# Key-factor building moved three steps later into the third pass, with factor loads reordered, one more pass unrolled, and block-3 query preparation and sync/Pool issue order shifted

A Trainium2 kernel in raw Bass, reviewed for correctness before it was run.

## The reference

~~~python
import numpy as np
import jax
import jax.numpy as jnp
def _softmax(x, axis=-1):
    return jax.nn.softmax(x, axis=axis)
def _gelu(x):
    return jax.nn.gelu(x, approximate=True)
def _silu(x):
    return jax.nn.silu(x)
def _sigmoid(x):
    return jax.nn.sigmoid(x)
def _layernorm(x, axis=-1, eps=1e-05):
    m = jnp.mean(x, axis=axis, keepdims=True)
    v = jnp.var(x, axis=axis, keepdims=True)
    return (x - m) / jnp.sqrt(v + eps)
def _scatter_add(tgt, idx, src, axis=0):
    return tgt.at[idx].add(src)
def _segment_sum(src, seg, n):
    return jax.ops.segment_sum(src, seg, n)
kernel_name = 'mk_adj_preln_d1_adj_r2_b2a7dd'
def setup_inputs(seed: int=0):
    np.random.seed(seed)
    _w = jnp.asarray
    def _rec_inputs():
        import jax
        import jax.numpy as jnp
        _gk = jax.random.key(seed)
        x = 7.22e-05 + 1 * jax.random.normal(jax.random.fold_in(_gk, 1), (4096, 512), jnp.float32)
        _a = jax.random.bernoulli(jax.random.fold_in(_gk, 2), 0.00195312, (4096, 4096))
        _a = jnp.logical_or(_a, jnp.swapaxes(_a, -1, -2))
        _a = jnp.logical_or(_a, jnp.eye(4096, dtype=bool))
        _af = _a.astype(jnp.float32)
        adj = _af
        return (x, adj)
    x, adj = _rec_inputs()
    def _L0_gnn_setup():
        import jax, jax.numpy as jnp
        import numpy as np
        N = 4096
        D = 512
        key = jax.random.key(seed)
        ks = jax.random.split(key, 13)
        w_scale = 1.0 / np.sqrt(D)
        inp = {'query': jax.random.normal(ks[0], (N, D), dtype=jnp.float32), 'key': jax.random.normal(ks[1], (N, D), dtype=jnp.float32), 'value': jax.random.normal(ks[2], (N, D), dtype=jnp.float32), 'adj_matrix': jax.random.randint(ks[3], (N, N), 0, 2).astype(jnp.float32), 'Wq': jax.random.normal(ks[4], (D, D), dtype=jnp.float32) * w_scale, 'bq': jax.random.normal(ks[5], (D,), dtype=jnp.float32) * 0.01, 'Wk': jax.random.normal(ks[6], (D, D), dtype=jnp.float32) * w_scale, 'bk': jax.random.normal(ks[7], (D,), dtype=jnp.float32) * 0.01, 'Wv': jax.random.normal(ks[8], (D, D), dtype=jnp.float32) * w_scale, 'bv': jax.random.normal(ks[9], (D,), dtype=jnp.float32) * 0.01, 'Wm': jax.random.normal(ks[10], (D, D), dtype=jnp.float32) * w_scale, 'bm': jax.random.normal(ks[11], (D,), dtype=jnp.float32) * 0.01}
        return inp
    _L0_gnn_all = _L0_gnn_setup()
    _L0_gnn_in = {k: v for k, v in _L0_gnn_all.items() if k in ('key', 'value', 'Wq', 'bq', 'Wk', 'bk', 'Wv', 'bv', 'Wm', 'bm')}
    del _L0_gnn_all
    return {'x': x, 'adj': adj, 'L0_gnn_key': _L0_gnn_in['key'], 'L0_gnn_value': _L0_gnn_in['value'], 'L0_gnn_Wq': _L0_gnn_in['Wq'], 'L0_gnn_bq': _L0_gnn_in['bq'], 'L0_gnn_Wk': _L0_gnn_in['Wk'], 'L0_gnn_bk': _L0_gnn_in['bk'], 'L0_gnn_Wv': _L0_gnn_in['Wv'], 'L0_gnn_bv': _L0_gnn_in['bv'], 'L0_gnn_Wm': _L0_gnn_in['Wm'], 'L0_gnn_bm': _L0_gnn_in['bm']}
def reference(x, adj, L0_gnn_key, L0_gnn_value, L0_gnn_Wq, L0_gnn_bq, L0_gnn_Wk, L0_gnn_bk, L0_gnn_Wv, L0_gnn_bv, L0_gnn_Wm, L0_gnn_bm):
    import jax
    import jax.numpy as jnp
    def _L0_gnn_ref(query, key, value, adj_matrix, Wq, bq, Wk, bk, Wv, bv, Wm, bm):
        import jax, jax.numpy as jnp
        import numpy as np
        N = 4096
        D = 512
        q = query @ Wq.T + bq
        k = key @ Wk.T + bk
        v = value @ Wv.T + bv
        scale = q.shape[0] ** 0.5
        scores = jnp.einsum('nd,md->nm', q, k) / scale
        adj_scores = scores * adj_matrix
        adj_scores = jnp.where(jnp.abs(adj_scores) < 1e-05, -1000000000.0, adj_scores)
        prob = jax.nn.softmax(adj_scores, axis=-1)
        x = jnp.einsum('nm,md->nd', prob, v)
        return x @ Wm.T + bm
    h = jnp.maximum(_layernorm(x, axis=-1), 0.0)
    x = x + _L0_gnn_ref(h, L0_gnn_key, L0_gnn_value, adj, L0_gnn_Wq, L0_gnn_bq, L0_gnn_Wk, L0_gnn_bk, L0_gnn_Wv, L0_gnn_bv, L0_gnn_Wm, L0_gnn_bm)
    return x
_drawn_inputs = setup_inputs
def setup_inputs(seed=0):
    import zlib
    import numpy as np
    out = dict(_drawn_inputs(seed))
    spreads = {}
    factors = {'L0_gnn_bq': 64.0, 'L0_gnn_bk': 64.0, 'L0_gnn_bv': 6.089, 'L0_gnn_bm': 5.69}
    for name, (base, spread) in spreads.items():
        noise = np.random.default_rng([zlib.crc32(name.encode()), seed]).standard_normal(out[name].shape)
        drawn = base * np.exp(spread * noise) if base else spread * noise
        out[name] = jnp.asarray(drawn.astype(out[name].dtype))
    for name, factor in factors.items():
        out[name] = (out[name] * factor).astype(out[name].dtype)
    return out
~~~

## The kernel before

This version passed the check below.

Parts that the change does not touch are left out, as marked.

~~~python
import concourse.bass as bass
from concourse import mybir
from contextlib import ExitStack
def adjacency_attention(nc, x, adj, key, value, Wq, bq, Wk, bk, Wv, bv, Wm, bm, out):
    fp32 = mybir.dt.float32
    fp16 = mybir.dt.float16
    bf16 = mybir.dt.bfloat16
    i32 = mybir.dt.int32
    ALU = mybir.AluOpType
    ACT = mybir.ActivationFunctionType
    X = mybir.AxisListType.X
    ABSMAX = bass.bass_isa.ReduceOp.absmax
    P = 128
    N, D = x.shape
    M = key.shape[0]
    ND = D // P
    CW = 512
    CM = CW // P
    NC = M // CW
    NB = N // P
    STEPS = NB * NC
    PASS = 2 * NC
    NPASS = STEPS // PASS
    LAG_P = 9
    LAG_V = 11
    NPAIR = NC // 2
    ADJ_SLOTS = 2
    EPS = 1e-5
    ROOT = float(N) ** 0.5
    TOP = 8192.0
    TOPQ = TOP / 2
    PSCALE = 16384.0
    EXPONENT = 0x7F800000
    assert ROOT == 64.0 and NC == 8 and N % (2 * P) == 0 and M % CW == 0 and D == 4 * P
    ctx = ExitStack()
    with ctx:
        def sb(name, shape, dt=fp32):
            return ctx.enter_context(nc.sbuf_tensor(name, shape, dt))
        def sem(name):
            return ctx.enter_context(nc.semaphore(name))
# ... lines 41 to 57 left out
        EARLY = {"bqc": ND, "bkc": ND, "bvc": ND, "ksum": NC, "vsum": NC + 2, "wmax": 5, "wpart": 2 * ND, "bdot": ND + 1}
        SMALL = {"ast": 7, "vb": 8, "bn": 6, "mv": 2, "rstd": 3, "qst": 6, "qfirst": 6, "rsum": 3}
# ... lines 60 to 70 left out
        FACTORS = ["B11", "B21", "B22", "T1", "T2", "T3", "T4"]
        kt = nc.dram_tensor("key_factors", [len(FACTORS), P, 4 * CW], fp16, kind="Internal")
# ... lines 73 to 81 left out
        def bank(name):
            return ctx.enter_context(nc.psum_tensor(name, [P, 512], fp32))
        S = [bank("S0"), bank("S1")]
        R = ctx.enter_context(nc.psum_tensor("R", [P, 4, 512], fp32))
        W, O, M0 = [R[:, 0, :], bank("W1")], [R[:, 1, :], R[:, 2, :]], R[:, 3, :]
        M1 = bank("M1")
        z0, z1 = Zbuf[:, 0, :], Zbuf[:, 1, :]
        def weight(z, at):
            return z[:, at:at + ND * D].rearrange("p (k d) -> p k d", k=ND)
        Wq_sb, Wk_sb = weight(z0, 0), weight(z0, ND * D)
# ... lines 92 to 99 left out
        FIRST_KEYS, ADJ_TURN = 2, 5
        FILLS = ["A"] * ND
# ... lines 102 to 104 left out
        RING = [W[0], O[0], O[1], M0]
        ROUND = {0: [W[0], O[0], O[1], S[0]], 1: [W[0], O[0], O[1], S[0]], 2: [W[0], O[0], O[1], S[1]]}
        B_BANKS = [M1, W[0], O[1], M0]
# ... lines 108 to 122 left out
        V_SQUARES = [0, 0, 0, 1, 2, 3, 4, 6, 10]
        V_TILES = [0] * 10 + [4 * n for n in range(1, 9)]
        def v_tiles(s, half):
            if not (isinstance(s.t, int) and s.t < len(V_TILES) - 1):
                return range(0)
            a, b = V_TILES[s.t], V_TILES[s.t + 1]
            middle = (a + b + 1) // 2
            return range(a, middle) if half == 0 else range(middle, b)
        HS = 512.0
        def k_stage(g):
            return Kbuf[:, g * 2048:(g + 1) * 2048].rearrange("p (j d) -> p j d", j=CM)
        def k_pair(g, half, s, n=1):
            at = (g * 2 + half) * ND * CW + s * CW
            return Kbuf[:, :].bitcast(fp16)[:, at:at + n * CW]
        V_PARTS = [(g * CM, CM) for g in range(NC - 1)] + [(M // P - 4, 2), (M // P - 2, 1), (M // P - 1, 1)]
        WM_STEP, SUM_STEP, BIAS_STEP, B_STEPS, B_OUT = 6, 7, 10, {7: 0, 8: 1, 9: 2, 10: 3}, (10, 11)
        VB_LARGEST, VB_SCALES = 8, 9
        V_LOADS = [(2,), (3,), (4, 5), (6, 7, 8, 9)]
# ... lines 141 to 144 left out
        def v_pair(j, half):
            at = (2 * j + half) * D
            return Vbuf[:, :].bitcast(fp16)[:, at:at + D]
        FIRST_ORDER, SECOND_ORDER = [0, 1, 2, 3, 4, 5, 7, 6], [6, 7, 0, 1, 2, 3, 4, 5]
        ONE, TWO = 7, 6
        def group_at(i, j):
            if isinstance(i, int) and i + j // PASS <= 0:
                return j % NC
            return (FIRST_ORDER if j % PASS < NC else SECOND_ORDER)[j % NC]
        def tile_of(i, j):
            g = group_at(i, j)
            return Zbuf[:, j // NC % 2, g * CW:(g + 1) * CW]
        def ring(q, h, s):
            at = (NC - 2) * 2 * ND * CW + (q * 4 + h * 2 + s) * CW
            return Kbuf[:, :].bitcast(fp16)[:, at:at + CW]
        def ring_slot(q):
            at = (NC - 2) * 2 * ND * CW + q * 4 * CW
            return Kbuf[:, :].bitcast(fp16)[:, at:at + 4 * CW]
        SUM_U, SUM_W = Zbuf[:, 1, ONE * CW:(ONE + 1) * CW], Zbuf[:, 1, TWO * CW:(TWO + 1) * CW]
        FULL_1, FULL_2 = Zbuf[:, 1, TWO * CW:(TWO + 1) * CW], Zbuf[:, 1, ONE * CW:(ONE + 1) * CW]
        mixes = Zbuf[:, 0, (NC - 2) * CW:NC * CW]
        qS = Zbuf[:, 1, 0:2 * CW].bitcast(fp16).rearrange("p (h s n) -> p h s n", h=2, s=2 * ND)
        UNIT = NC - 2
        XF = W[0]
        CHAIN = {"T1": 3, "T2": 2, "T4": 2, "T3": 3}
        PIECES = [(t, s) for s in range(2) for t in CHAIN]
        def chain_before(m):
            return sum(CHAIN[t] for t, _ in PIECES[:m])
        def top_bank(what):
            return {"A": W[1], "VB": O[0]}.get(what, M1)
        def blk(ap, s):
            return ap[:, s * P:(s + 1) * P]
        w_in = [sem(f"w_in{k}") for k in range(ND)]
        m_in, wv_in, bm_in = sem("m_in"), sem("wv_in"), sem("bm_in")
        b_in = sem("b_in")
        k_in = [sem(f"k_in{g}") for g in range(NC)]
        v_in = [sem(f"v_in{g}") for g in range(len(V_PARTS))]
        x_in = sem("x_in")
        x2_in = sem("x2_in")
# ... lines 184 to 241 left out
        pv_done = sem("pv_done")
        split_seen, slot_seen = sem("split_seen"), sem("slot_seen")
        rsum_ready = sem("rsum_ready")
        outp_done = sem("outp_done")
        xr_ready = sem("xr_ready")
        res_ready = sem("res_ready")
        kb_stored, kt_stored = sem("kb_stored"), sem("kt_stored")
        kr_in = [sem(f"kr_in{q}") for q in range(4)]
        x_step, kt_hi, kt_lo = sem("x_step"), sem("kt_hi"), sem("kt_lo")
        s_steps, s_made, s_hi, s_ready = sem("s_steps"), sem("s_made"), sem("s_hi"), sem("s_ready")
        unit_mm, p1_ready, mixed, y_ready = sem("unit_mm"), sem("p1_ready"), sem("mixed"), sem("y_ready")
        Q_SMALL = 5
        TOPS = {"A": 1, "K0": 2, "K1": 3, "K2": 4, "K3": 5, "VB": 6}
        KPAIRS = {"K0": (0, 1), "K1": (1, 2), "K2": (2, 3), "K3": (3, 4)}
        def wait(eng, s, v):
            if not (isinstance(v, int) and v <= 0):
                eng.wait_ge(s, v)
        class Step:
            def __init__(self, i, j):
                self.t, self.j, self.c, self.p = PASS * i + j, j, j % NC, (j // NC) % 2
                self.b = 2 * i + j // NC
                fixed = isinstance(i, int)
                t, b = (self.t, self.b) if fixed else (PASS + j, 2 + j // NC)
                late = fixed and i > 0
                self.has_scores = not late or t < STEPS
                self.has_max = t >= 1 and (not late or t - 1 < STEPS)
                self.has_P = t >= LAG_P and (not late or t - LAG_P < STEPS)
                self.has_V = t >= LAG_V and (not late or t - LAG_V < STEPS)
                self.i = i
                if fixed and self.t < NC:
                    self.pb, self.pc = 1, self.t - 1
                elif fixed and self.t < NC + 5:
                    self.pb, self.pc = 2, self.t - NC
                elif self.c >= 5:
                    self.pb, self.pc = self.b + 2, self.c - 5
                else:
                    self.pb, self.pc = self.b + 1, self.c + 3
                self.n = self.pb + 1
                self.has_prep = not late or self.pb < NB
                self.has_next = not late or b + 1 < NB
                self.has_exp = b >= 1 and (not late or b - 1 < NB)
                self.has_out = b >= 2 and (not late or b - 2 < NB)
                self.more_adj = not late or t + ADJ_SLOTS < STEPS
                self.more_x = not late or self.pb + 1 < NB
                self.pair = NPAIR * 2 * i + (j - LAG_P) // 2
                self.p_turn = PASS // 2 * i + (j - LAG_P + 1) // 2
                self.p_before = PASS // 2 * i + (j - LAG_P) // 2
                self.v_turn = PASS // 2 * i + (j - LAG_V) // 2
                self.splits_q = self.pc == 4
                self.g = group_at(i, j)
                self.in_slot = NC * (j // NC) + self.g if fixed and i == 1 else j
                self.strassen = self.has_scores and (not fixed or i >= 2)
                self.unit = j - UNIT if self.strassen and UNIT <= j < UNIT + 4 else None
                self.unit_before = 3 * (i - 2)
                self.making = j if fixed and i == 1 else j - PASS if fixed and i == 0 else None
                self.adj_n = (PASS // ADJ_SLOTS) * i + j // ADJ_SLOTS
        def by_pool(j):
            return j % 4 == 3 and j > 3
        def in_pairs(eng, j):
            n = sum(by_pool(k) == by_pool(j) for k in range(j + 1))
            eng.wait_ge(v_ready2 if by_pool(j) else v_ready, n)
        LAST = LAG_V + 5
        SECOND_ROW = 9
        def second(s):
            u = s.j - LAG_P
            return u % 2 == 1 and not (isinstance(s.t, int) and s.t - LAG_P < SECOND_ROW)
        def spare(u):
            return isinstance(u, int) and u >= STEPS - NC and u // 2 % 2 == 0
# ... lines 310 to 314 left out
            return pT[:, turn, :, :, :]
        def landed(eng, u, turn, before):
            if spare(u):
                wait(eng, pT_spare[turn], 16 * (spares(u) + before))
            else:
                wait(eng, pT_in[turn], 16 * (u // 2 - spares(u) + before))
        def last_out(s):
            return isinstance(s.t, int) and s.b - 2 == NB - 1
        def rows_p(s):
            if spare(s.t - LAG_P):
                return qT[:, (s.j - LAG_P) % 2, :, :, :].rearrange("p h s n -> p h (s n)")
            return osb[:, :].bitcast(fp16).rearrange("p (h n) -> p h n", h=2) if second(s) else ph[:, :, :]
        FIRST = 2
        def run(engine, step):
            for i in range(FIRST):
                for j in range(PASS):
                    step(Step(i, j))
            with engine.Fori(FIRST, NPASS - 1) as i:
                for j in range(PASS):
                    step(Step(i, j))
            for j in range(PASS):
                step(Step(NPASS - 1, j))
            for j in range(LAST):
                step(Step(NPASS, j))
        block = ctx.enter_context(nc.Block())
        @block.sync
        def _(sp):
# ... lines 342 to 346 left out
            wqv, wkv = [w.rearrange("(p k) d -> p k d", k=ND) for w in (Wq, Wk)]
            for k in range(ND):
                sp.dma_start(Wq_sb[:, k, :], wqv[:, k, :]).then_inc(w_in[k], 16)
                sp.dma_start(Wk_sb[:, k, :], wkv[:, k, :]).then_inc(w_in[k], 16)
            sp.dma_start(xq[:, :], x[0:P, :]).then_inc(x_in, 16)
            for g in range(NC):
                if g == ADJ_TURN:
                    for t in range(ADJ_SLOTS):
                        load_adj(0, t, t)
                sp.dma_start(k_stage(g), kv[g, :, :, :]).then_inc(k_in[g], 16)
            def load_factor(what, q):
                sp.dma_start(ring_slot(q), kt[FACTORS.index(what), :, :]).then_inc(kr_in[q], 16)
            def load_values(parts):
                for g in parts:
                    j, m = V_PARTS[g]
                    sp.dma_start(v_stage(j, m).rearrange("p (j d) -> p j d", j=m), vv[:, j:j + m, :]).then_inc(v_in[g], 16)
            sp.dma_start(Wm_sb, Wm.rearrange("(k p) d -> p k d", p=P)).then_inc(m_in, 16)
            sp.dma_start(Wv_sb, Wv.rearrange("(p k) d -> p k d", k=ND)).then_inc(wv_in, 16)
            load_values([0, 1])
            sp.wait_ge(dot_done, 1)
            sp.dma_start(xq[:, :], x[P:2 * P, :]).then_inc(x_in, 16)
            sp.dma_start(obias[:, :], bm.partition_broadcast(P)).then_inc(bm_in, 16)
            def step(s):
                if s.unit == 0:
                    wait(sp, unit_mm, s.unit_before + 1)
                    load_factor("B22", 0)
                    wait(sp, unit_mm, s.unit_before + 2)
                    load_factor("T3", 1)
                if s.unit == 1:
                    wait(sp, scores_done, s.t)
                    load_factor("T4", 2)
                if s.has_scores and s.more_adj:
                    wait(sp, z1_ready, s.t + 1)
                    sp.sem_inc(slot_seen, 1)
                    load_adj(s.b + (s.c + ADJ_SLOTS) // NC, group_at(s.i, s.j + ADJ_SLOTS), s.j % ADJ_SLOTS)
                rows = row[:, :, :].rearrange("p h d -> p (h d)")
                if s.pc == 2 and s.has_prep:
                    wait(sp, h_split, s.n - 1)
                    sp.sem_inc(split_seen, 1)
                    wait(sp, outp_done, s.n - 4)
                    sp.sem_inc(slot_seen, 1)
                    sp.dma_start_transpose(ho[:, :, :, :].rearrange("p h s n -> p (h s) n"), rows).then_inc(h_in, 16)
                if s.has_P:
                    u = s.j - LAG_P
                    wait(sp, p_lo, s.t - LAG_P + 1)
                    sp.sem_inc(split_seen, 1)
                    turn = s.t - LAG_P
                    if not isinstance(s.t, int) or turn < STEPS - NC:
                        wait(sp, pv_done, s.t - LAG_P - 1)
                    elif turn >= STEPS - NC + 2:
                        wait(sp, pv_done, turn - 3)
                    sp.sem_inc(slot_seen, 1)
                    sp.dma_start_transpose(slot_of(turn, u % 2).rearrange("p h m n -> p (h m) n"),
                                           rows_p(s).rearrange("p h n -> p (h n)"))\
                        .then_inc(pT_spare[u % 2] if spare(turn) else pT_in[u % 2], 16)
                if s.c == 4 and s.has_out and not last_out(s):
                    wait(sp, o_split, s.b - 1)
                    sp.sem_inc(split_seen, 1)
                    if s.has_next:
                        wait(sp, qp_done, s.b + 2)
                        sp.sem_inc(slot_seen, 1)
                    sp.dma_start_transpose(ho[:, :, :, :].rearrange("p h s n -> p (h s) n"), rows).then_inc(o_in, 16)
                if s.splits_q and s.has_prep:
                    wait(sp, q_split, s.n - 1)
                    sp.sem_inc(split_seen, 1)
                    wait(sp, scores_done, NC * (s.n - 2))
                    sp.sem_inc(slot_seen, 1)
                    sp.dma_start_transpose(qT[:, 1 - s.p, :, :, :].rearrange("p h s n -> p (h s) n"), rows).then_inc(q_in, 16)
                    if s.more_x:
                        sp.dma_start(xq[:, :], x[bass.ds((s.pb + 1) * P, P), :]).then_inc(x_in, 16)
                first_out = isinstance(s.t, int) and s.b == 2
                if s.c == first_out and s.has_out:
                    o = s.b - 2
                    if first_out:
                        in_pairs(sp, M // P - 2)
                    wait(sp, stored, 16 * o)
                    sp.dma_start(xr[:, :], x[bass.ds(o * P, P), :]).then_inc(x2_in, 16)
                if isinstance(s.t, int) and s.t < len(V_LOADS):
                    load_values(V_LOADS[s.t])
                if s.making is not None:
                    if 0 <= s.making < 3:
                        factor, g, at = (("B11", ONE, 0), ("B21", ONE, 2), ("B22", TWO, 2))[s.making]
                        src = Kbuf[:, :].bitcast(fp16)[:, g * 2 * ND * CW:(g + 1) * 2 * ND * CW]\
                            .rearrange("p (h n) -> p h n", h=2)[:, :, at * CW:(at + 2) * CW]
                        sp.dma_start(kt[FACTORS.index(factor), :, :].rearrange("p (h n) -> p h n", h=2), src).then_inc(kb_stored, 16)
                    if s.making >= 0:
                        (t, part), half = PIECES[s.making // 2], s.making % 2
                        dst = kt[FACTORS.index(t), :, :].rearrange("p (h s n) -> p h s n", h=2, s=2)
                        sp.wait_ge(kt_lo, s.making + 1)
                        sp.dma_start(dst[:, :, part, half * 256:(half + 1) * 256], tb[:, :, :]).then_inc(kt_stored, 16)
                if s.strassen and s.j < 4:
                    if s.j == 0:
                        sp.wait_ge(kb_stored, 16 * 3)
                        sp.wait_ge(kt_stored, 16 * 2 * len(PIECES))
                        wait(sp, scores_done, PASS * (s.i - 1) + UNIT + 4)
                    load_factor(("B11", "T2", "B21", "T1")[s.j], s.j)
                if s.c == 7 and s.has_out:
                    o = s.b - 2
                    if last_out(s):
                        for h in range(2):
                            sp.wait_ge(res_ready, o + 1 + h)
                            sp.dma_start(out[o * P:(o + 1) * P, h * 256:(h + 1) * 256], xr[:, h * 256:(h + 1) * 256]).then_inc(stored, 16)
                    else:
                        wait(sp, res_ready, o + 1)
                        sp.dma_start(out[bass.ds(o * P, P), :], xr[:, :]).then_inc(stored, 16)
            run(sp, step)
            sp.wait_ge(stored, 16 * (NB + 1))
        @block.gpsimd
        def _(pool):
# ... lines 456 to 465 left out
            identity(1)
            def rstd_of(n):
                wait(pool, stats_ready, n)
                nc.gpsimd.tensor_tensor(rstd[:, 0:1], mv[:, 1:2], eps[:, :], ALU.add).then_inc(var_ready, 1)
# ... lines 470 to 491 left out
            for k in range(ND):
                pool.wait_ge(w_in[k], 32)
                weighted_sum(sum_q, term, Wk_sb[:, k, :], k, bqc, q_sum)
                if k == ND - 2:
                    rstd_of(1)
            def root_of(what):
                pool.wait_ge(wide_done, TOPS[what])
# ... lines 499 to 518 left out
            def row_mixes(i):
                wait(pool, q_in, 16 * (2 * i + 1))
                wait(pool, p_lo, PASS * (i - 1) + NC + 2)
                for p, full in enumerate((FULL_1, FULL_2)):
                    hi, lo = [qT[:, p, h, :, :].rearrange("p s n -> p (s n)") for h in range(2)]
                    nc.gpsimd.tensor_tensor(full, hi, lo, ALU.add).then_inc(s_steps, 1)
                s1, s2, s3, s4 = [mixes[:, k * 256:(k + 1) * 256] for k in range(4)]
                a11, a12, a21, a22 = FULL_1[:, 0:256], FULL_1[:, 256:512], FULL_2[:, 0:256], FULL_2[:, 256:512]
                wait(pool, s_steps, 4 * (i - 2) + 2)
                nc.gpsimd.tensor_tensor(s1, a21, a22, ALU.add).then_inc(s_steps, 1)
                nc.gpsimd.tensor_tensor(s3, a11, a21, ALU.subtract)
                wait(pool, s_steps, 4 * (i - 2) + 3)
                nc.gpsimd.tensor_tensor(s2, s1, a11, ALU.subtract).then_inc(s_steps, 1)
                wait(pool, s_steps, 4 * (i - 2) + 4)
                nc.gpsimd.tensor_tensor(s4, a12, s2, ALU.subtract).then_inc(s_made, 1)
            def step(s):
                if s.pc == 0 and s.has_prep:
                    rstd_of(s.n)
                if isinstance(s.t, int):
                    if s.t == 0:
                        root_of("K2")
                    if s.t == 1:
                        first_row_units(2)
                    if s.t == 2:
                        root_of("K3")
                    if s.t == 3:
                        first_row_units(3)
                    if s.t == VB_LARGEST:
                        root_of("VB")
# ... lines 548 to 551 left out
                    for k in range(ND):
                        weighted_sum(sum_o, term_o, WmT[:, k, :], k, bvc, o_sum)
                if isinstance(s.t, int) and s.t == VB_SCALES:
                    pool.wait_ge(v_small, 4)
                    for j in filter(by_pool, range(M // P)):
                        nc.gpsimd.tensor_scalar(v_stage(j), v_stage(j), v_scale, None, ALU.mult).then_inc(v_scaled, 1)
                for half in range(2):
                    for j in v_tiles(s, half):
                        if by_pool(j):
                            pool.wait_ge(v_hi, j + 1)
                            nc.gpsimd.tensor_tensor(v_pair(j, 1), v_stage(j), v_pair(j, 0), ALU.subtract)\
                                .then_inc(v_ready2, 1)
                if isinstance(s.t, int) and s.t == STEPS - PASS:
                    pool.wait_ge(kt_stored, 16 * 2 * len(PIECES))
                    identity(2)
                if s.c == 2 and s.has_out:
                    wait(pool, x2_in, 16 * (s.b - 1))
                    if isinstance(s.t, int) and s.b == 2:
                        pool.wait_ge(bias_read, 1)
                    nc.gpsimd.tensor_tensor(xr[:, :], xr[:, :], obias[:, :], ALU.add).then_inc(xr_ready, 1)
                if s.strassen and s.j == 3:
                    row_mixes(s.i)
            run(pool, step)
        @block.tensor
        def _(pe):
# ... lines 577 to 586 left out
            def project_q(n, out_before):
                if isinstance(n, int) and n == 1:
                    pe.wait_ge(hT_ready, 1)
                else:
                    wait(pe, h_in, 16 * (n - 1))
                wait(pe, res_ready, out_before)
                for s in range(ND):
                    last = split_product(M1[:, :], [ho[:, h, s, :] for h in range(2)],
                                         [A_sb[:, h, s, :] for h in range(2)], s == 0, s == ND - 1)
                last.then_inc(qp_done, 1)
# ... lines 597 to 722 left out
            def step(s):
# ... lines 724 to 778 left out
                if s.has_V:
# ... lines 780 to 784 left out
                    if jw % NC == 0:
                        wait(pe, o_split, s.b - 2)
                        if isinstance(s.t, int) and s.t < LAG_V + PASS:
                            pe.wait_ge(bias_read, 1)
                            if s.t > LAG_V:
                                pe.wait_ge(start_dve, reads(len(FILLS) - 1, False))
                    if isinstance(s.t, int) and s.t < LAG_V + NC:
                        for m in range(CM):
# ... lines 793 to 816 left out
                if s.c == 6 and s.has_out and last_out(s):
                    for h, ps in enumerate((M1, O[1 - s.p])):
                        pe.wait_ge(res_ready, s.b - 2)
                        for f in range(ND):
                            if h == 0 and f % 2 == 0:
                                pe.wait_ge(last_lo, f // 2 + 1)
                            last = split_product(ps[:, 0:256], [ho[:, k, f, :] for k in range(2)],
                                                 [B_sb[:, k, f, h * 256:(h + 1) * 256] for k in range(2)], f == 0, f == ND - 1)
                        last.then_inc(outp_done, 1)
                if s.c == 6 and s.has_out and not last_out(s):
                    wait(pe, o_in, 16 * (s.b - 1))
# ... lines 828 to 830 left out
                    for f in range(ND):
                        last = split_product(M1[:, :], [ho[:, h, f, :] for h in range(2)],
                                             [B_sb[:, h, f, :] for h in range(2)], f == 0, f == ND - 1)
                    last.then_inc(outp_done, 1)
            run(pe, step)
        @block.scalar
        def _(act):
            for n, b in enumerate((bq, bk, bv)):
                act.dma_start(bias_rows[n:n + 1, :], b.rearrange("(a d) -> a d", a=1)).then_inc(b_in, 16)
            def h_T(n, out_before):
                wait(act, xT_done, n)
                wait(act, outp_done, out_before)
                nc.scalar.activation(ho[:, 0, :, :].rearrange("p s n -> p (s n)"), M0[:, :], ACT.Copy).then_inc(h_hi, 1)
            def q_high(n, p):
                wait(act, qTp_done, n)
# ... lines 846 to 928 left out
            def step(s):
# ... lines 930 to 946 left out
                if s.making is not None and s.making >= 0:
                    half = s.making % 2
                    act.wait_ge(x_step, chain_before(s.making // 2 + 1))
                    wait(act, kt_stored, 16 * s.making)
                    nc.scalar.activation(tb[:, 0, :], XF[:, half * 256:(half + 1) * 256], ACT.Copy).then_inc(kt_hi, 1)
                if isinstance(s.t, int):
# ... lines 953 to 973 left out
                if s.strassen and s.j == 4:
                    wait(act, s_made, s.i - 1)
                    wait(act, p_lo, PASS * (s.i - 1) + NC + 3)
                    nc.scalar.activation(qS[:, 0, :, :].rearrange("p s n -> p (s n)"), mixes, ACT.Copy).then_inc(s_hi, 1)
                for j in v_tiles(s, 1):
                    value_high(j)
                if s.pc == 1 and s.has_prep:
# ... lines 981 to 983 left out
                    wait(act, o_in, 16 * (s.n - 4))
                    nc.scalar.activation(row[:, 0, :], xq[:, :], ACT.Copy, scale=rstd[:, 2:3]).then_inc(h_hi, 1)
                if s.c == 3 and s.has_out and last_out(s):
                    act.wait_ge(outp_done, NB - 1)
                    for h in range(2):
                        act.wait_ge(last_T, h + 1)
                        nc.scalar.activation(ho[:, 0, 2 * h:2 * h + 2, :].rearrange("p s n -> p (s n)"), (M0, W[0])[h][:, 0:256],
                                             ACT.Copy).then_inc(last_hi, 1)
                if s.c == 3 and s.has_out and not last_out(s):
                    wait(act, rsum_ready, 3 * (s.b - 1))
                    wait(act, pv_done, NC * (s.b - 1))
                    wait(act, q_in, 16 * (s.b + 1) if s.has_next else 16 * (NB - 1))
                    nc.scalar.activation(row[:, 0, :], O[s.p][:, :], ACT.Copy, scale=rsum[:, 2:3]).then_inc(o_hi, 1)
                if s.splits_q and s.has_prep:
                    wait(act, q_scaled, s.n)
                    wait(act, h_in, 16 * (s.n - 1))
                    nc.scalar.activation(row[:, 0, :], xq[:, :], ACT.Copy).then_inc(q_hi, 1)
                if isinstance(s.t, int):
                    if s.t in (0, 1):
# ... lines 1003 to 1008 left out
        def _(dve):
# ... lines 1010 to 1118 left out
            def low_of_pair(high, low, scale):
# ... lines 1120 to 1123 left out
                fill += 2
            def largest(at, weights):
                for n, w in enumerate(weights):
                    last = nc.vector.tensor_reduce(wmax[:, at + n:at + n + 1], w.rearrange("p k d -> p (k d)"), X,
# ... lines 1128 to 1199 left out
            def make_factor(m):
# ... lines 1201 to 1207 left out
                for k, (first, second, op) in enumerate(terms[t]):
                    wait(dve, x_step, chain_before(m) + k)
                    nc.vector.tensor_tensor(XF[:, :], XF[:, :] if first is None else first,
                                            XF[:, :] if second is None else second, op).then_inc(x_step, 1)
            def tile_max(s):
                if s.has_max:
# ... lines 1214 to 1233 left out
            def step(s):
# ... lines 1235 to 1246 left out
                if s.has_scores:
# ... lines 1248 to 1257 left out
                    wait(dve, adj_in[s.j % ADJ_SLOTS], 16 * (s.adj_n + 1))
                    wait(dve, p_lo, s.t - PASS - s.j + s.in_slot + 1)
                    wait(dve, drop_ready, s.t)
                    shift = rs[:, r, 3, s.g // 2:s.g // 2 + 1]
# ... lines 1262 to 1274 left out
                if isinstance(s.t, int):
# ... lines 1276 to 1281 left out
                    if s.t == VB_LARGEST:
                        dve.wait_ge(v_sum, len(V_PARTS))
                        nc.vector.tensor_reduce(wmax[:, 4:5], vsum[:, :], X, ALU.max).then_inc(part_max, 1)
                if s.pc == 0 and s.has_prep:
# ... lines 1286 to 1295 left out
                if s.making is not None and s.making >= 0:
                    dve.wait_ge(kt_hi, s.making + 1)
                    half = s.making % 2
                    nc.vector.tensor_tensor(tb[:, 1, :], XF[:, half * 256:(half + 1) * 256], tb[:, 0, :], ALU.subtract).then_inc(kt_lo, 1)
# ... lines 1300 to 1310 left out
                if s.has_scores:
                    wait(dve, abs_ready, s.t + 1)
                    if s.pc == 0 and s.has_prep:
                        wait(dve, bn_ready, s.n)
                    nc.vector.tensor_scalar(drop[:, :], drop[:, :], rs[:, r, 1, s.g // 2:s.g // 2 + 1], rs[:, r, 2, s.g // 2:s.g // 2 + 1], ALU.is_lt, ALU.mult)\
# ... lines 1316 to 1323 left out
                if isinstance(s.t, int):
# ... lines 1325 to 1329 left out
                    if s.t == VB_LARGEST - 2:
                        dve.wait_ge(m_in, 16)
                        largest(2, (Wm_sb,)).then_inc(wm_seen, 1)
                    if s.t == VB_LARGEST - 1:
                        dve.wait_ge(wv_in, 16)
                        largest(3, (Wv_sb,)).then_inc(wv_seen, 1)
                    if s.t == VB_LARGEST:
                        widest_product("VB", 3)
                if s.pc == 0 and s.has_prep:
                    mean_var()
                if s.pc == 1 and s.has_prep:
                    normalise(s.n)
                if s.making is not None and s.making % 2 == 1 and -1 <= s.making < 2 * len(PIECES) - 2:
                    make_factor((s.making + 1) // 2)
                if s.c == 3 and s.has_out:
                    o, q = s.b - 2, s.p
                    wait(dve, exp_done, NPAIR * (o + 1))
                    nc.vector.tensor_reduce(rsum[:, 0:1], psums[:, q, :], X, ALU.add).then_inc(rsum_ready, 1)
                    wait(dve, rsum_ready, 3 * o + 1)
                    nc.vector.tensor_scalar(rsum[:, 1:2], rsum[:, 0:1], PSCALE, None, ALU.mult).then_inc(rsum_ready, 1)
                    wait(dve, rsum_ready, 3 * o + 2)
                    nc.vector.reciprocal(rsum[:, 2:3], rsum[:, 1:2]).then_inc(rsum_ready, 1)
                    if last_out(s):
                        dve.wait_ge(rsum_ready, 3 * NB)
                        dve.wait_ge(pv_done, STEPS)
# ... lines 1355 to 1357 left out
                        for h in range(2):
                            dve.wait_ge(last_hi, h + 1)
                            nc.vector.tensor_tensor(ho[:, 1, 2 * h:2 * h + 2, :].rearrange("p s n -> p (s n)"), (M0, W[0])[h][:, 0:256],
                                                    ho[:, 0, 2 * h:2 * h + 2, :].rearrange("p s n -> p (s n)"), ALU.subtract)\
                                .then_inc(last_lo, 1)
                    else:
                        wait(dve, o_hi, o + 1)
                        nc.vector.scalar_tensor_tensor(out=row[:, 1, :], in0=O[q][:, :], scalar=rsum[:, 2:3], in1=row[:, 0, :],
                                                       op0=ALU.mult, op1=ALU.subtract).then_inc(o_split, 1)
                if s.pc == 1 and s.has_prep:
                    wait(dve, h_hi, s.n)
                    wait(dve, rstd_ready, s.n)
                    nc.vector.scalar_tensor_tensor(out=row[:, 1, :], in0=xq[:, :], scalar=rstd[:, 2:3], in1=row[:, 0, :],
                                                   op0=ALU.mult, op1=ALU.subtract).then_inc(h_split, 1)
                if s.pc == 2 and s.has_prep:
                    wait(dve, h_split, s.n - 1)
                    row_dot(s.n)
                if s.pc == 3 and s.has_prep:
                    row_scales(s.n, xq[:, :])
                    row_mix(s.n, rstd[:, 1:2])
                    row_units(s.n, 1 - s.p, 0, NPAIR, 2 * (s.n - 2))
                if s.splits_q and s.has_prep:
                    wait(dve, q_hi, s.n)
                    nc.vector.tensor_tensor(row[:, 1, :], xq[:, :], row[:, 0, :], ALU.subtract).then_inc(q_split, 1)
                if s.c == 6 and s.has_out:
                    wait(dve, outp_done, s.b - 1)
                    wait(dve, xr_ready, s.b - 1)
                    if isinstance(s.t, int):
                        dve.wait_ge(ounit_ready, 1)
                    if last_out(s):
                        for h, ps in enumerate((M1, O[1 - s.p])):
                            dve.wait_ge(outp_done, NB + h)
                            cols = slice(h * 256, (h + 1) * 256)
                            nc.vector.scalar_tensor_tensor(out=xr[:, cols], in0=ps[:, 0:256], scalar=ounit[:, :], in1=xr[:, cols],
# ... lines 1392 to 1396 left out
_INS = ["x", "adj", "L0_gnn_key", "L0_gnn_value", "L0_gnn_Wq", "L0_gnn_bq", "L0_gnn_Wk", "L0_gnn_bk",
        "L0_gnn_Wv", "L0_gnn_bv", "L0_gnn_Wm", "L0_gnn_bm"]
_OUTS = [((4096, 512), "float32")]
def kernel(**inputs):
# ... lines 1401 to 1406 left out
    for name in _INS:
        a = _np.ascontiguousarray(inputs[name])
        arrays[f"in_{name}_dram"] = a
        args.append(nc.dram_tensor(f"in_{name}_dram", a.shape, _mybir.dt.from_np(a.dtype), kind="ExternalInput").ap())
    for i, (shape, dtype) in enumerate(_OUTS):
        dt = _mybir.dt.from_np(_np.dtype(dtype))
        args.append(nc.dram_tensor(f"out_{i}_dram", shape, dt, kind="ExternalOutput").ap())
# ... lines 1414 to 1417 left out
~~~

## The change

The change spreads the start-up work more evenly. The four fp16 key-factor combinations T1 to T4 are built over steps 19 to 34 instead of 16 to 31, and preparation of query block 3 starts one step later. Since the build now runs into the third pass, that pass is unrolled, and its factor loads are gated on the progress each load needs rather than on every store. The row transposes for h and Pool's variance step also change place in their engines' order, so that they block less of the other work.

~~~diff
--- before.py
+++ after.py
@@ -163,9 +163,9 @@
         SUM_U, SUM_W = Zbuf[:, 1, ONE * CW:(ONE + 1) * CW], Zbuf[:, 1, TWO * CW:(TWO + 1) * CW]
         FULL_1, FULL_2 = Zbuf[:, 1, TWO * CW:(TWO + 1) * CW], Zbuf[:, 1, ONE * CW:(ONE + 1) * CW]
         mixes = Zbuf[:, 0, (NC - 2) * CW:NC * CW]
         qS = Zbuf[:, 1, 0:2 * CW].bitcast(fp16).rearrange("p (h s n) -> p h s n", h=2, s=2 * ND)
-        UNIT = NC - 2
+        UNIT, MAKE_STEP = NC - 2, 19
         XF = W[0]
         CHAIN = {"T1": 3, "T2": 2, "T4": 2, "T3": 3}
         PIECES = [(t, s) for s in range(2) for t in CHAIN]
         def chain_before(m):
@@ -269,10 +269,12 @@
                 self.has_V = t >= LAG_V and (not late or t - LAG_V < STEPS)
                 self.i = i
                 if fixed and self.t < NC:
                     self.pb, self.pc = 1, self.t - 1
-                elif fixed and self.t < NC + 5:
+                elif fixed and self.t < 14:
                     self.pb, self.pc = 2, self.t - NC
+                elif fixed and self.t < 21:
+                    self.pb, self.pc = 3, self.t - 14
                 elif self.c >= 5:
                     self.pb, self.pc = self.b + 2, self.c - 5
                 else:
                     self.pb, self.pc = self.b + 1, self.c + 3
@@ -292,9 +294,9 @@
                 self.in_slot = NC * (j // NC) + self.g if fixed and i == 1 else j
                 self.strassen = self.has_scores and (not fixed or i >= 2)
                 self.unit = j - UNIT if self.strassen and UNIT <= j < UNIT + 4 else None
                 self.unit_before = 3 * (i - 2)
-                self.making = j if fixed and i == 1 else j - PASS if fixed and i == 0 else None
+                self.making = self.t - MAKE_STEP if fixed and MAKE_STEP - 1 <= self.t < MAKE_STEP + 2 * len(PIECES) else None
                 self.adj_n = (PASS // ADJ_SLOTS) * i + j // ADJ_SLOTS
         def by_pool(j):
             return j % 4 == 3 and j > 3
         def in_pairs(eng, j):
@@ -323,9 +325,9 @@
         def rows_p(s):
             if spare(s.t - LAG_P):
                 return qT[:, (s.j - LAG_P) % 2, :, :, :].rearrange("p h s n -> p h (s n)")
             return osb[:, :].bitcast(fp16).rearrange("p (h n) -> p h n", h=2) if second(s) else ph[:, :, :]
-        FIRST = 2
+        FIRST = 3
         def run(engine, step):
             for i in range(FIRST):
                 for j in range(PASS):
                     step(Step(i, j))
@@ -355,8 +357,15 @@
                         load_adj(0, t, t)
                 sp.dma_start(k_stage(g), kv[g, :, :, :]).then_inc(k_in[g], 16)
             def load_factor(what, q):
                 sp.dma_start(ring_slot(q), kt[FACTORS.index(what), :, :]).then_inc(kr_in[q], 16)
+            def h_T(s):
+                wait(sp, h_split, s.n - 1)
+                sp.sem_inc(split_seen, 1)
+                wait(sp, outp_done, s.n - 4)
+                sp.sem_inc(slot_seen, 1)
+                sp.dma_start_transpose(ho[:, :, :, :].rearrange("p h s n -> p (h s) n"), row[:, :, :].rearrange("p h d -> p (h d)"))\
+                    .then_inc(h_in, 16)
             def load_values(parts):
                 for g in parts:
                     j, m = V_PARTS[g]
                     sp.dma_start(v_stage(j, m).rearrange("p (j d) -> p j d", j=m), vv[:, j:j + m, :]).then_inc(v_in[g], 16)
@@ -366,11 +375,15 @@
             sp.wait_ge(dot_done, 1)
             sp.dma_start(xq[:, :], x[P:2 * P, :]).then_inc(x_in, 16)
             sp.dma_start(obias[:, :], bm.partition_broadcast(P)).then_inc(bm_in, 16)
             def step(s):
+                rows = row[:, :, :].rearrange("p h d -> p (h d)")
+                if s.pc == 2 and s.has_prep and not (isinstance(s.t, int) and s.t < PASS):
+                    h_T(s)
                 if s.unit == 0:
                     wait(sp, unit_mm, s.unit_before + 1)
                     load_factor("B22", 0)
+                    sp.wait_ge(kt_stored, 16 * 2 * len(PIECES))
                     wait(sp, unit_mm, s.unit_before + 2)
                     load_factor("T3", 1)
                 if s.unit == 1:
                     wait(sp, scores_done, s.t)
@@ -378,15 +391,10 @@
                 if s.has_scores and s.more_adj:
                     wait(sp, z1_ready, s.t + 1)
                     sp.sem_inc(slot_seen, 1)
                     load_adj(s.b + (s.c + ADJ_SLOTS) // NC, group_at(s.i, s.j + ADJ_SLOTS), s.j % ADJ_SLOTS)
-                rows = row[:, :, :].rearrange("p h d -> p (h d)")
-                if s.pc == 2 and s.has_prep:
-                    wait(sp, h_split, s.n - 1)
-                    sp.sem_inc(split_seen, 1)
-                    wait(sp, outp_done, s.n - 4)
-                    sp.sem_inc(slot_seen, 1)
-                    sp.dma_start_transpose(ho[:, :, :, :].rearrange("p h s n -> p (h s) n"), rows).then_inc(h_in, 16)
+                if s.pc == 2 and s.has_prep and isinstance(s.t, int) and s.t < PASS:
+                    h_T(s)
                 if s.has_P:
                     u = s.j - LAG_P
                     wait(sp, p_lo, s.t - LAG_P + 1)
                     sp.sem_inc(split_seen, 1)
@@ -423,10 +431,10 @@
                     sp.dma_start(xr[:, :], x[bass.ds(o * P, P), :]).then_inc(x2_in, 16)
                 if isinstance(s.t, int) and s.t < len(V_LOADS):
                     load_values(V_LOADS[s.t])
                 if s.making is not None:
-                    if 0 <= s.making < 3:
-                        factor, g, at = (("B11", ONE, 0), ("B21", ONE, 2), ("B22", TWO, 2))[s.making]
+                    if s.making in (1, 3, 5):
+                        factor, g, at = (("B11", ONE, 0), ("B21", ONE, 2), ("B22", TWO, 2))[s.making // 2]
                         src = Kbuf[:, :].bitcast(fp16)[:, g * 2 * ND * CW:(g + 1) * 2 * ND * CW]\
                             .rearrange("p (h n) -> p h n", h=2)[:, :, at * CW:(at + 2) * CW]
                         sp.dma_start(kt[FACTORS.index(factor), :, :].rearrange("p (h n) -> p h n", h=2), src).then_inc(kb_stored, 16)
                     if s.making >= 0:
@@ -436,11 +444,17 @@
                         sp.dma_start(dst[:, :, part, half * 256:(half + 1) * 256], tb[:, :, :]).then_inc(kt_stored, 16)
                 if s.strassen and s.j < 4:
                     if s.j == 0:
                         sp.wait_ge(kb_stored, 16 * 3)
-                        sp.wait_ge(kt_stored, 16 * 2 * len(PIECES))
+                        sp.wait_ge(x_step, chain_before(7))
                         wait(sp, scores_done, PASS * (s.i - 1) + UNIT + 4)
-                    load_factor(("B11", "T2", "B21", "T1")[s.j], s.j)
+                    if s.j == 1:
+                        sp.wait_ge(kt_stored, 16 * 10)
+                    if s.j == 2:
+                        sp.wait_ge(x_step, chain_before(8))
+                    if s.j == 3:
+                        sp.wait_ge(kt_stored, 16 * 12)
+                    load_factor(("B21", "T1", "B11", "T2")[s.j], (2, 3, 0, 1)[s.j])
                 if s.c == 7 and s.has_out:
                     o = s.b - 2
                     if last_out(s):
                         for h in range(2):
@@ -531,9 +545,9 @@
                 nc.gpsimd.tensor_tensor(s2, s1, a11, ALU.subtract).then_inc(s_steps, 1)
                 wait(pool, s_steps, 4 * (i - 2) + 4)
                 nc.gpsimd.tensor_tensor(s4, a12, s2, ALU.subtract).then_inc(s_made, 1)
             def step(s):
-                if s.pc == 0 and s.has_prep:
+                if s.pc == 0 and s.has_prep and isinstance(s.t, int) and s.t < NC:
                     rstd_of(s.n)
                 if isinstance(s.t, int):
                     if s.t == 0:
                         root_of("K2")
@@ -560,8 +574,10 @@
                         if by_pool(j):
                             pool.wait_ge(v_hi, j + 1)
                             nc.gpsimd.tensor_tensor(v_pair(j, 1), v_stage(j), v_pair(j, 0), ALU.subtract)\
                                 .then_inc(v_ready2, 1)
+                if s.pc == 0 and s.has_prep and not (isinstance(s.t, int) and s.t < NC):
+                    rstd_of(s.n)
                 if isinstance(s.t, int) and s.t == STEPS - PASS:
                     pool.wait_ge(kt_stored, 16 * 2 * len(PIECES))
                     identity(2)
                 if s.c == 2 and s.has_out:
@@ -1338,9 +1354,9 @@
                 if s.pc == 0 and s.has_prep:
                     mean_var()
                 if s.pc == 1 and s.has_prep:
                     normalise(s.n)
-                if s.making is not None and s.making % 2 == 1 and -1 <= s.making < 2 * len(PIECES) - 2:
+                if s.making is not None and s.making % 2 == 1 and s.making < 2 * len(PIECES) - 2:
                     make_factor((s.making + 1) // 2)
                 if s.c == 3 and s.has_out:
                     o, q = s.b - 2, s.p
                     wait(dve, exp_done, NPAIR * (o + 1))
~~~

## The check

The check is the build for the chip, then a run in the instruction-level simulator with its race detector on. The run must end, and the outputs must be finite and agree with the reference within bounds. The ways it can end:

A. it passes
B. a data race: two accesses to the same memory (SBUF, PSUM or DRAM) that nothing orders, a PSUM bank conflict among them
C. a semaphore race: a wait that different increments can meet, or an increment or clear that is not ordered with a wait and can change what the wait sees
D. deadlock or hang: instructions wait on each other for ever, whether the build finds the cycle, the simulator stops, or the run times out
E. NaN or inf turns up in an output or on the way
F. wrong values: finite, but they differ from the reference by more than the check allows
G. a read of memory that was never written or still holds another tile's data, or an access out of bounds
H. the build refuses the kernel: no space, an operand or instruction that the hardware rules do not allow, or a check of the builder such as low-precision accumulation
I. the chip stops the program with an error

## The review, before the run

**Factor counts.** `making` is now `self.t - MAKE_STEP`, running from -1 at t=18 to 15 at t=34.
- The odd values -1..13 give `make_factor(0..7)`, eight pieces. The values 0..15 give sixteen stores.
- `chain_before` is 0, 3, 5, 7, 10, 13, 15, 17, 20.
- With `FIRST = 3`, steps 32 to 34 are Python integers, so `making` exists there. Symbolic steps get `None`.

**Ring slots over live keys (highest risk).** The ring covers key groups 6 and 7. Slots 0/1 are the high and low halves of TWO; slots 2/3 are those of ONE.
- B21 goes to slot 2 at j=0 after `x_step` 17, when pieces 0..6 are finished. Piece 7 is T3 part 1. The store table puts B11 and B21 in ONE and B22 in TWO, so B12 is in TWO. T3 = B22 - B12 therefore no longer reads ONE.
- Slots 0/1 are overwritten only after `chain_before(8)` = 20.
- Pass-1 scores read groups 6 and 7 at t=22..25. `PASS * (s.i - 1) + UNIT + 4` = 26 covers them.
- The three raw-key stores, now at `making` 1, 3 and 5, are covered by `kb_stored` 48.
- Names still map to the same slots (B11→0, T2→1, B21→2, T1→3), so per-slot `kr_in` counts are unchanged.

**DRAM factors.** T1 is pieces 0 and 4, ten stores, wait 160. T2 ends with piece 5, twelve stores, wait 192. T3 and T4 follow the full 256 wait at unit 0. Other stores in flight write other factors.

**Partial waits on a shared DMA semaphore.** ACT does `wait(act, kt_stored, 16 * s.making)` before refilling `tb`, and SP issues the next store only after `kt_lo`. One such store is in flight at a time, so 160 and 192 are unambiguous.

**XF = W[0] into pass 2.** The last readers are ACT and DVE at t=34. SP waits for `kt_lo` 16 in step 34 before loading B11, so PE's use of slot 0 or 1 follows those reads. PE units start at t=38, behind later DVE steps. Pass 1 already showed that the ordinary steps leave W[0] alone.

**Deadlock over factor building.** ACT at `making` m needs store m-1 from SP's previous step. SP at t=32..34 waits for `kt_lo` of its own step, `x_step` 17 from DVE t=30, and `x_step` 20 from DVE t=32. No wait points forward.

**h_T moved ahead of the adjacency and T4 loads.** At j=7 it needs `h_split` from DVE's step 6 and `outp_done` b-1 from PE's step 6. T4 is loaded only after `scores_done` of step 6 and feeds the Winograd term of the last unit, so PE step 6 should not need it. Adjacency for t and t+1 was already requested.

**Block-3 schedule.** pc 0..4 now falls on t=14..18.
- `1 - s.p` is still 1 at t=17 and t=18.
- `q_in` reaches 48 from step 18, before ACT's wait at t=19.
- `h_in` reaches 48 at t=16.
- The visible pc-based waits use `s.n`, which the shift does not alter.

**Pool order.** At t=8 `rstd_of(3)` now follows `root_of("VB")`. DVE issues `widest_product` before `mean_var`, so the order agrees. At t=14 it follows the value tiles, which depend on ACT's value work. Its first consumer is step 15.

**Unrolled pass 2.** `unit_before` is 0 and `in_slot` is `j`, the same values the loop's first trip had. Fixed Strassen steps were already exercised in pass 15. Apart from `making` and DVE's `ounit_ready` wait, the visible start-up integer-step conditions end before t=32.

Shapes, dtypes and arithmetic are unchanged.

**Least trust:** the unshown PE call to `project_q`. If its `out_before` came from `s.b` rather than `s.n`, it could demand an output that is not made until t=22. SP and ACT both use `s.n - 4` for the matching waits, so this is unlikely.

A 79%, B 6%, C 3%, D 7%, E 0.5%, F 3%, G 0.5%, H 0.7%, I 0.3%.

Forecast: A

## The result

The version passed the check. It also gave the right result on a Trainium2 chip.

## Which parts matter

Each of these was run through the same check:

- the change without its part at lines 373 to 388 (from `wait(sp, unit_mm, s.unit_before + 2)`) of the kernel before: failed with a data race ("RaceCondition: Single-core race (core 0) / WRITE(ho) without proper synchronization with prior op WRITE(ho) that updates h_in to 48, but this WRITE only waited on h_in >= 32. Both are SDMA packets (numbered per (queue, engine) ring, over the whole run, in the order their producers registered them): prior is packets on HWDGE queue of SP (qSPDynamicHW) engines 0,1,2,3,4,5,6,7,8,9,10,11,12,13,14,15 (#62 on engine 0); current is packets on HWDGE queue of SP (qSPDynamicHW) engines 0,1,2,3,4,5,6,7,8,9,10,11,12,13,14,15 (#64 on engine 0): the two DMAs spray the")
- the change without its part at lines 427 to 442 (from `if 0 <= s.making < 3:`) of the kernel before: deadlocked ("DeadlockException: Deadlock detected! / simulate(): machine quiescent with 8 timeline(s) still parked — deadlock: /   core 0 I-1332: parked on SemWait { wait: SyncWait { sync_type: semaphore, id: 185, ant_name: Some("q_in"), wait_mode: sem_ge_imm, wait_value: Some(80), wait_reg: None }, receive_overhead_ns: 8 }")

## Why

**One transpose of `ho` per block.** The early call is guarded by `not (isinstance(s.t, int) and s.t < PASS)` and the late one by `s.t < PASS`, so exactly one fires per block. Block 1 transposes at t=3, block 2 at t=10 and block 3 at t=16, bringing `h_in` to 16, 32 and 48.

The first run with a part left out restores the old unconditional transpose beside the early call. From t=16 each block is then transposed twice. At that step `h_split` is already met and `s.n - 4` is 0, and the adjacency load's `z1_ready` wait between them says nothing of the transpose, so no wait orders the second write after the first. The tool reports exactly this: a prior write that "updates h_in to 48", and a second that "only waited on h_in >= 32". Both ran on SP's queue, which does not by itself order one DMA's writes after another's. The Trainium skill's page "DMA: Bandwidth & Descriptors" says the same of DMAs sharing a queue.

**The load gates.** In SP's step the store of a piece comes first and the block `if s.strassen and s.j < 4` comes later. Stores run from t=19 to t=34, one per step. At t=32 `making` is 13, so fourteen stores have been issued and `kt_stored` can reach at most 224.

The second run restores the old `sp.wait_ge(kt_stored, 16 * 2 * len(PIECES))`, which is 256, at t=32, together with the old raw-key store steps and the old load order. The two missing stores stand on SP itself, in steps 33 and 34, after that wait. SP therefore waits for its own later instructions. The reported wait for `q_in` 80 fits: the fifth query transpose is block 5, with pc 4 at t=33, also behind the stuck wait. The tool line does not name the engine. Pool's `row_mixes(2)`, reached at t=35, asks for that value.

The new gates look only backwards. `x_step` 17 comes from DVE at t=30 and `x_step` 20 from t=32. `kt_stored` 160 and 192 come from stores issued by t=28 and t=30. SP first asks for the full 256 in unit 0 at t=38.

**Live keys under the ring.** Slots 0/1 cover `TWO` and slots 2/3 cover `ONE`. At t=32 only T3 part 1, piece 7, is still to be made. Loading B21 into slot 2 after `chain_before(7)` spares that piece's keys if it reads only `TWO`. B11 enters slot 0 only after `chain_before(8)`. Keeping the old order, with B11 into slot 0 at j=0 under the gate of 17, would allow piece 7's keys to be overwritten (not run).

**DRAM factors.** T1 is pieces 0 and 4, complete after ten stores. T2 ends with piece 5, after twelve. A partial count is trustworthy because store m needs `kt_lo` m+1. That needs `kt_hi` m+1, and ACT gives it only after `wait(act, kt_stored, 16 * s.making)`. One store is in flight at a time.

**The third unrolled pass.** `making` exists only for a fixed `i`, and steps 32 to 34 need it. With `FIRST = 2` the eighth `make_factor` and the last three stores would not be emitted, and SP would wait for `x_step` 20 for ever at t=34 (not run).

**Not settled.** The `terms` table and most PE lines are left out, so the claim that piece 7 reads only `TWO` rests on names and on the clean run. The first omission also appears to drop the new `kt_stored` wait before the T3 load, but its race occurs long before t=38, so that wait is untested. The move of the raw-key stores to `making` 1, 3 and 5, the Pool reordering and the new block-3 timing have no run of their own. No run shows that any of the moves helps speed.

## On a chip

A simulator pass alone leaves open whether real DMA and engine timing keeps to the same orders; here the version also gave the right result on a Trainium2 chip. The visible transposes all go out from SP, so the silent corruption between two transposing streams that the Trainium skill's page "DMA: Bandwidth & Descriptors" describes has no second stream in the code shown. Nothing shown tells how many chip runs were made or how fast they were.

## The review in hindsight

The forecast was right. The deciding steps were the counted gates: "`x_step` 17 from DVE t=30, and `x_step` 20 from DVE t=32", with ten and twelve stores for T1 and T2, and "No wait points forward". The second omission confirms that kind of count, since the old 256 at t=32 points two stores forward.

Two gaps remain. The review placed the early `h_T` call in time but never checked that the two guards exclude each other. The first omission shows that this exclusion is what keeps `ho` from being written twice. It also took T3 as B22 - B12, with B12 in `TWO`, from names and the store table; the lines that would show it are left out.

The place it trusted least, `out_before` in `project_q`, caused no failure in the passing run. No run isolates it.

## What to carry to other kernels

When work is moved later, recount every wait that asks for all of it: if the waiting engine also issues the remaining work further down its own program, it deadlocks on itself, as the run with the old full-count wait did. When an instruction is moved by splitting it over two guarded places, check that the guards exclude each other on every trip. Two DMAs that write the same bytes from one queue still race unless something orders the second after the first one's full count.
